# A change to a kernel

A Trainium2 kernel in raw Bass. Each change is traced through the code before it is run; then its result is given, and at the end why.

## The inputs

From the reference program:

~~~python
kernel_name = 'mk_seq_preln_d1_jaxref_r4_89ed1e'
_drawn_inputs = setup_inputs
def setup_inputs(seed: int=0):
    np.random.seed(seed)
    _w = jnp.asarray
    def _L0_attn_setup():
        import jax, jax.numpy as jnp
        import numpy as np
        ALPHA = 1.2
        A = 1.0
        BANDWIDTH = 1.0
        D_INTRINSIC = 2
        SPHERE_RADIUS = 1.0
        NUM_HEADS = 16
        HIDDEN = 256
        HEAD_DIM = HIDDEN // NUM_HEADS
        EPS = 1e-07
        def _l2norm(t):
            n = jnp.sqrt(jnp.sum(t * t, axis=-1, keepdims=True))
            return t / jnp.maximum(n, 1e-12)
        key = jax.random.key(seed)
        k1, k2, k3, k4, k5 = jax.random.split(key, 5)
        B, S = (2, 512)
        scale = 0.02
        return {'x': jax.random.normal(k1, (B, S, HIDDEN), dtype=jnp.float32), 'w_qkv': jax.random.normal(k2, (3 * HIDDEN, HIDDEN), dtype=jnp.float32) * scale, 'b_qkv': jnp.zeros((3 * HIDDEN,), dtype=jnp.float32), 'w_out': jax.random.normal(k3, (HIDDEN, HIDDEN), dtype=jnp.float32) * scale, 'b_out': jnp.zeros((HIDDEN,), dtype=jnp.float32)}
    _L0_attn_in = _L0_attn_setup()
    def _L0_ffn_setup():
        import jax, jax.numpy as jnp
        import numpy as np
        TOP_K = 2
        key = jax.random.key(seed)
        ks = jax.random.split(key, 8)
        B, S, D = (2, 512, 256)
        N_r, N_s = (16, 2)
        u = jax.random.normal(ks[0], (B, S, D), dtype=jnp.float32)
        centroids = jax.random.normal(ks[1], (N_r, D), dtype=jnp.float32)
        expert_biases = jnp.zeros((N_r,), dtype=jnp.float32)
        Wr = jax.random.normal(ks[2], (N_r, D, D), dtype=jnp.float32) * (1.0 / np.sqrt(D))
        br = jax.random.normal(ks[3], (N_r, D), dtype=jnp.float32) * 0.01
        Ws = jax.random.normal(ks[4], (N_s, D, D), dtype=jnp.float32) * (1.0 / np.sqrt(D))
        bs = jax.random.normal(ks[5], (N_s, D), dtype=jnp.float32) * 0.01
        return {'u': u, 'centroids': centroids, 'expert_biases': expert_biases, 'Wr': Wr, 'br': br, 'Ws': Ws, 'bs': bs}
    _L0_ffn_in = _L0_ffn_setup()
    _d = {'L0_attn_x': _L0_attn_in['x'], 'L0_attn_w_qkv': _L0_attn_in['w_qkv'], 'L0_attn_b_qkv': _L0_attn_in['b_qkv'], 'L0_attn_w_out': _L0_attn_in['w_out'], 'L0_attn_b_out': _L0_attn_in['b_out'], 'L0_ffn_centroids': _L0_ffn_in['centroids'], 'L0_ffn_expert_biases': _L0_ffn_in['expert_biases'], 'L0_ffn_Wr': _L0_ffn_in['Wr'], 'L0_ffn_br': _L0_ffn_in['br'], 'L0_ffn_Ws': _L0_ffn_in['Ws'], 'L0_ffn_bs': _L0_ffn_in['bs']}
    _x0 = _d['L0_attn_x']
    _d['L0_attn_x'] = jax.random.normal(jax.random.fold_in(jax.random.key(seed), 1), (2, 2048, 256), dtype=_x0.dtype)
    del _x0
    return _d
def setup_inputs(seed=0):
    import zlib
    import numpy as np
    out = dict(_drawn_inputs(seed))
    spreads = {'L0_attn_b_qkv': (0.0, 0.1),
     'L0_attn_b_out': (0.0, 0.1),
     'L0_ffn_expert_biases': (0.0, 0.8)}
    factors = {'L0_attn_w_qkv': 8.0, 'L0_ffn_br': 8.0, 'L0_ffn_bs': 8.0}
    for name, (base, spread) in spreads.items():
        noise = np.random.default_rng([zlib.crc32(name.encode()), seed]).standard_normal(out[name].shape)
        drawn = base * np.exp(spread * noise) if base else spread * noise
        out[name] = jnp.asarray(drawn.astype(out[name].dtype))
    for name, factor in factors.items():
        out[name] = (out[name] * factor).astype(out[name].dtype)
    return out
~~~

## The kernel

This version passes the check below. Parts that the changes do not touch are left out, as marked.

~~~python
import concourse.bass as bass
from concourse import mybir
from contextlib import ExitStack
def pre_ln_arccos_attention_moe_kernel(nc, x, w_qkv, b_qkv, w_out, b_out, centroids, expert_biases,
                                       Wr, br, Ws, bs, out):
    fp32 = mybir.dt.float32
    bf16 = mybir.dt.bfloat16
    i32 = mybir.dt.int32
    ALU = mybir.AluOpType
    ACT = mybir.ActivationFunctionType
    AX = mybir.AxisListType
    B, S, D = x.shape
    P = 128
    HD = 16
    H = D // HD
    NH = B * H
    KT = S // P
    BT = KT // 2
    NB = 2 * NH
    KC = D // P
    NR = Wr.shape[0]
    NS = Ws.shape[0]
    G = 4
    NG = B * S // (G * P)
    GPB = NG // B
# ... lines 26 to 33 left out
    qk_parts = nc.dram_tensor("qk_parts", (2, 3, NH, HD, S), bf16, kind="Internal").ap()
    head_out = nc.dram_tensor("head_out", (NH, 4, 32, 512), fp32, kind="Internal").ap()
    row_scale = nc.dram_tensor("row_scale", (NH, 4, 512), fp32, kind="Internal").ap()
    v_park = nc.dram_tensor("v_park", (KT, P, D), fp32, kind="Internal").ap()
    NE = NR + 1
    NC = (NE + 1) // 2
    NX = NR + NS
    expert_w = nc.dram_tensor("expert_w", (NC, P, KC, 2 * D), fp32, kind="Internal").ap()
    ctx = ExitStack()
    with ctx:
# ... lines 44 to 50 left out
        V = sb("V", [P, NH, KT, HD], fp32)
# ... lines 52 to 57 left out
        NBIAS = 4 * D + NR
        bias3 = sb("bias3", [3, NBIAS], bf16)
        ones3 = sb("ones3", [3, P], bf16)
# ... lines 61 to 68 left out
        identb = sb("identb", [P, P], bf16)
# ... lines 70 to 73 left out
        def carve(dims, dt=fp32, parts=P):
# ... lines 75 to 80 left out
            assert at[0] <= 2 * BT * S
# ... lines 82 to 88 left out
        psum = pb("psum", [P, 8, 512], fp32)
# ... lines 90 to 92 left out
        w_t = late[:, 0:KC * 3 * D].rearrange("p (k n) -> p k n", k=KC)
# ... lines 94 to 163 left out
        assert TURNS == 2
        def real(k, j):
            return not isinstance(k, int) or 0 <= 2 * G * k + j < NT
        def weight_piece(i):
            bank = banks[i % 2]
            if i < 6:
                return w_t[:, :, i * P:(i + 1) * P], bank[:, 0:KC * P].rearrange("p (k n) -> p k n", k=KC)
# ... lines 171 to 199 left out
        def store_parts(sp, k, m, blocks=range(4)):
            hold(sp, pt0_ok, (2 * k + m) * G + G)
            hold(sp, pt1_ok, (2 * k + m) * G + G)
            for c in blocks:
                for p in range(3):
                    dst = qk_parts[c // 2, p, bass.ds((k // (GPB // 2)) * H + c % 2 * 8, 8), :,
                                   bass.ds((k % (GPB // 2)) * 2 * GT + m * GT, GT)]
                    sp.dma_start(dst, parts_t[m][:, p * 4 + c, :]).then_inc(parts_out[m], 16)
        with nc.Block() as block:
            @block.gpsimd
            def _(pool):
# ... lines 211 to 216 left out
                nc.gpsimd.memset(identb[:, :], 0.0).then_inc(made, 1)
                nc.gpsimd.memset(ones3[:, :], 1.0).then_inc(made, 1)
# ... lines 219 to 223 left out
                for m in (ident, identb):
# ... lines 225 to 258 left out
            def _(sp):
# ... lines 260 to 263 left out
                for a, b, src in ((0, 3 * D, b_qkv), (3 * D, 4 * D, b_out), (4 * D, NBIAS, expert_biases)):
                    sp.dma_start(bias_row[:, a:b], src.rearrange("(a n) -> a n", a=1)).then_inc(b_in, 16)
                for dst, src in ((wo_nat, w_out.rearrange("(c p) d -> p c d", p=P)), (cen_nat, centroids),
                                 (be_rows[0:NR, :], br), (be_rows[NR:NX, :], bs)):
                    sp.dma_start(dst, src).then_inc(e_in, 16)
                sp.wait_ge(bias_ok, 5)
                for i in range(3):
                    sp.dma_start(bias3[i:i + 1, :], bias_part[i]).then_inc(b3_in, 16)
# ... lines 272 to 274 left out
            def _(act):
                for i in range(0, 8, 2):
                    act.wait_ge(w_ps, i + 1)
                    dst, src = weight_piece(i)
                    nc.scalar.activation(dst, src, ACT.Copy).then_inc(w_sb[0], 1)
# ... lines 280 to 328 left out
            def _(dve):
# ... lines 330 to 396 left out
                for i in range(1, 8, 2):
                    dve.wait_ge(w_ps, i + 1)
                    dst, src = weight_piece(i)
                    nc.vector.tensor_copy(dst, src).then_inc(w_sb[1], 1)
# ... lines 401 to 406 left out
            def _(pe):
                pe.wait_ge(made, 11 + NR)
                pe.wait_ge(w_in, 16)
                for i in range(8):
# ... lines 411 to 414 left out
                    for kc in range(KC):
# ... lines 416 to 418 left out
                        elif i == 6:
# ... lines 420 to 437 left out
                def project(k, j):
# ... lines 439 to 444 left out
                    for dst, a, b, done in ((ps_qk[j % 2], 0, 2 * D, qk_ps), (ps_v[j % 2], 2 * D, 3 * D, v_ps)):
                        for c in range(KC):
                            mm = nc.tensor.matmul(dst, xn_t[j // G][:, c, q:q + P], w_t[:, c, a:b],
                                                  start=(c == 0), stop=(c == KC - 1))
                        mm.then_inc(done, 1)
                def parts_rows(k, j):
                    t = 2 * G * k + j
                    pe.wait_ge(low_ok, t + 1)
                    for half, (ok, ps) in enumerate(((pt0_ok, pt0_ps), (pt1_ok, pt1_ps))):
                        wait(pe, ok, t)
                        for b in range(8 * half, 8 + 4 * half):
                            mm = nc.tensor.transpose(ps_pt[half][:, (b - 8 * half) * P:(b - 8 * half + 1) * P],
                                                     parts[j % 4][:, b // 4, b % 4 * P:(b % 4 + 1) * P],
                                                     identb[:, :])
                        mm.then_inc(ps, 1)
# ... lines 460 to 465 left out
                slots(pe, slot)
                pe.wait_ge(b3_in, 48)
        nc.disable_value_cache = True
        ps_sum = banks[0]
        CW = 1024
        PER = S // CW
        ps_cos = [psum[:, 1 + 2 * b:3 + 2 * b, :].rearrange("p a b -> p (a b)") for b in range(2)]
        first = KC * 3 * D
        tk_x = late[:, first:first + D]
        tk_xt = late[:, first + D:first + 2 * D].rearrange("p (k n) -> p k n", k=KC)
        tk_qk = late[:, first + 2 * D:first + 4 * D]
        tk_rest = late[:, first + 4 * D:first + 6 * D]
        tk_parts = late[:, first + 6 * D:first + 9 * D].bitcast(bf16).rearrange("p (a n) -> p a n", a=3)
        tk_rows = late[:, first + 6 * D:first + 9 * D].bitcast(bf16).rearrange("p (a n) -> p a n", a=12)
        tk_v = late[:, first + 9 * D:first + 10 * D]
        assert first + 10 * D == NH // 2 * KT * HD
        late_v = late.rearrange("p (t h d) -> p t h d", t=KT, h=H)
        ps_tv = banks[5]
        ps_tqk = banks[6]
        tk_in = sem("tk_in")
        tk_xn = sem("tk_xn")
        tk_xt_ps = sem("tk_xt_ps")
        tk_xt_ok = sem("tk_xt_ok")
        tk_ps = sem("tk_ps")
        tk_raw = sem("tk_raw")
        tk_sq = sem("tk_sq")
        tk_qn = sem("tk_qn")
        tk_split = sem("tk_split")
        tk_low = sem("tk_low")
        tk_pt_ps = sem("tk_pt_ps")
        tk_pt_ok = sem("tk_pt_ok")
        tk_v_out = sem("tk_v_out")
        tk_out = sem("tk_out")
        tk_step = sem("tk_step")
        v_in = sem("v_in")
        TOKENS = KT
        cos_ps = sem("cos_ps")
        cos_ok = sem("cos_ok")
        square_ok = sem("square_ok")
        first_act = sem("first_act")
        first_pool = sem("first_pool")
        first_log = sem("first_log")
        log_ok = sem("log_ok")
        half_ok = sem("half_ok")
        sums_ok = sem("sums_ok")
        atan_ok = sem("atan_ok")
        log2_ok = sem("log2_ok")
        score_ok = sem("score_ok")
        nc_ok = sem("nc_ok")
        vp_ok = sem("vp_ok")
        sum_ps = sem("sum_ps")
        sum_ok = sem("sum_ok")
        head_stored = sem("head_stored")
# ... lines 519 to 525 stand in the diff
        assert at[0] <= BT * S
        w_ring = [room[:, i * 1024:(i + 1) * 1024].rearrange("p (k n) -> p k n", k=KC) for i in range(3)]
        side_den, side_nrow, side_scl = (room[0:4 * H, i * 512:(i + 1) * 512] for i in range(3))
        side_raw = room[:, 3072:3584].rearrange("p (c n) -> p c n", c=KC)
        side_scale = room[:, 3584:4096].rearrange("p (c n) -> p c n", c=KC)
        side_u = room[:, 3584:4096].rearrange("p (a d) -> p a d", a=2)
        ps_side = banks[5:7]
        ps_misc = banks[7]
        e_nat = rows2
        e_other = u2_t[:, :, :, :].rearrange("p h c n -> p (h c n)").rearrange("p (k n) -> p k n", k=KC)
        e_t = e_other
        cut = [0]
        def small(*dims):
            n = 2
            for d in dims:
                n *= d
            v = small2[:, cut[0]:cut[0] + n]
            cut[0] += n
            return v.rearrange("p (a d) -> p a d", a=2) if dims else v
        s_stat, s_mean = small(6), small(2)
        s_log, s_inv, s_tmp = small(), small(), small()
        s_top, s_sum, s_max = small(), small(), small()
        s_exp, s_eq, s_first, s_left = small(NR), small(NR), small(NR), small(NR)
        NQ = 2 * H + 1
        tk_stat, tk_mean = small2[:, 0:6], small2[:, 6:8]
        tk_sum, tk_inv, tk_tmp = (small2[:, 8 + i * NQ:8 + (i + 1) * NQ] for i in range(3))
        MAGIC = float(0x5f3759df)
        CHUNKS = {2: (0, 4), 3: (4, NC)}
        def halves(m):
            return [(c, h) for c in range(*CHUNKS.get(m, (0, 0))) for h in range(2)]
        en_in = sem("en_in")
        en_sum = sem("en_sum")
        et_ps = sem("et_ps")
        et_ok = sem("et_ok")
        et_out = sem("et_out")
        side_sums = sem("side_sums")
        side_scl_ok = sem("side_scl_ok")
        side_scl_out = sem("side_scl_out")
        side_in = sem("side_in")
        side_attn = sem("side_attn")
        side_y = sem("side_y")
        side_var = sem("side_var")
        side_inv = sem("side_inv")
        side_u_ok = sem("side_u_ok")
        side_u_ps = sem("side_u_ps")
        side_ut = sem("side_ut")
        side_l_ps = sem("side_l_ps")
        side_log = sem("side_log")
        side_l_ok = sem("side_l_ok")
        side_exp = sem("side_exp")
        side_gate = sem("side_gate")
        side_g_ps = sem("side_g_ps")
        side_gt = sem("side_gt")
# ... lines 579 to 589 left out
        def summed(m, beside, piece):
            return beside == "tail" and m in (0, 3) and piece == 1
# ... lines 592 to 600 left out
        assert at[0] <= BT * S
# ... lines 602 to 666 left out
        assert NS == 2 and NR % 4 == 0 and WEIGHTS < SIDE and NR == TOKENS
        def periods(engine, emit):
            for m in range(4):
                emit(0, m, "weights" if m == 3 else "")
            with engine.Fori(1, WEIGHTS - 1) as k:
                for m in range(4):
                    emit(k, m, "weights")
            for m in range(4):
                emit(WEIGHTS - 1, m, "weights")
            with engine.Fori(WEIGHTS, SIDE) as k:
                for m in range(4):
                    emit(k, m, "")
            for m in range(4):
                emit(SIDE, m, "tail")
            with engine.Fori(SIDE + 1, LAST) as k:
                for m in range(4):
                    emit(k, m, "tail")
            for m in range(4):
                emit(LAST, m, "tail")
        def expert(k, m):
            return 0 if isinstance(k, int) and k == 0 else 4 * (k - 1) + m + 1
        def has(k, m):
            return not (isinstance(k, int) and 4 * k + m >= NB)
        def new_token(k, m):
            return not (isinstance(k, int) and (expert(k, m) >= TOKENS or (k == 0 and m < 3)))
        def old_token(k, m):
            return not (isinstance(k, int) and k == 0)
        def starts(k, m):
            return isinstance(k, int) and k == SIDE and m == 0
        def ends(k, m):
            return isinstance(k, int) and 4 * k + m == NB - 1
        with nc.Block() as block:
            @block.sync
            def _(sp):
                def side_chunk(k, c):
                    if c >= 3 or not isinstance(k, int) or k > SIDE:
                        hold(sp, side_e_ok, (k - SIDE) * 2 * NE + (4 * (c - 2) if c >= 3 else (-6, -2, 0)[c]))
                    wide = D if c == NC - 1 else 2 * D
                    sp.dma_start(w_ring[c % 3][:, :, 0:wide], expert_w[c, :, :, 0:wide]).then_inc(side_w[c % 3], 16)
                def side_rows(k):
                    t2 = k - SIDE
                    if not isinstance(k, int) or k > SIDE:
# ... lines 709 to 719 left out
                def side_before(k, m):
                    if m == 0 and isinstance(k, int) and k == SIDE:
                        sp.wait_ge(head_stored, H * 16)
                        sp.wait_ge(et_out, NE * 16)
                        for dst, r in ((side_den, HD), (side_nrow, HD + 1)):
                            sp.dma_start(dst, head_out[0:H, :, r, :].rearrange("h j s -> (h j) s")
# ... lines 726 to 741 left out
                def side_store(k):
                    hold(sp, side_e_ok, (k - SIDE + 1) * 2 * NE)
                    sp.dma_start(out_rows[bass.ds((k - SIDE) * 2 * P, 2 * P), :].rearrange(
# ... lines 745 to 751 left out
                def load_token(t):
                    sp.dma_start(tk_x, x_rows[bass.ds((KT + t) * P, P), :]).then_inc(tk_in, 16)
                def token_after(k, m):
                    t = expert(k, m)
                    if old_token(k, m):
                        hold(sp, tk_pt_ok, t * 2)
                        for c in range(4):
                            for p in range(3):
                                sp.dma_start(qk_parts[c // 2, p, H + c % 2 * 8:H + c % 2 * 8 + 8, :, bass.ds((t - 1) * P, P)],
                                             tk_rows[:, p * 4 + c, :]).then_inc(tk_out, 16)
                    if new_token(k, m):
# ... lines 763 to 770 left out
                def emit(k, m, beside):
                    n = 4 * k + m
                    if beside == "tail":
                        side_before(k, m)
                    if beside == "weights":
                        if isinstance(k, int) and k == 0:
                            for e, dst in enumerate((e_nat[:, :, :], e_other)):
                                sp.dma_start(dst, Ws[e].rearrange("(c p) d -> p c d", p=P)).then_inc(en_in, 16)
# ... lines 779 to 781 left out
                    if beside == "weights" and not old_token(k, m) and new_token(k, m):
                        load_token(0)
                    if ends(k, m):
# ... lines 785 to 788 left out
                        for dst, row in sum_rows:
                            for own, q in sum_halves:
                                sp.dma_start(dst[own:own + 4 * (H - 1), :],
# ... lines 792 to 805 left out
                    else:
# ... lines 807 to 810 left out
                        if ends(k, m):
                            for dst, row in sum_rows:
                                for own, q in sum_halves:
                                    sp.dma_start(dst[own + 4 * (H - 1):own + 4 * H, :], evac[row:P:32, q]).then_inc(t_sums, 16)
                            sp.dma_start(raw[P - HD:P, KC - 1, :], evac[0:HD, :]).then_inc(raw_in, 16)
                    if beside == "weights":
                        hold(sp, et_ok, expert(k, m) + 1)
                        if isinstance(k, int) and k == 0:
                            dst = expert_w[NC - 1, :, :, 0:D]
                        else:
                            dst = expert_w[bass.ds(2 * (k - 1) + m // 2, 1), :, :, m % 2 * D:(m % 2 + 1) * D].rearrange(
                                "o p k n -> (o p) k n")
                        sp.dma_start(dst, e_t).then_inc(et_out, 16)
                    if beside == "weights":
                        token_after(k, m)
                    if beside == "tail" and not ends(k, m):
# ... lines 827 to 835 left out
            def _(pe):
                def cosines(dst, m, i, q0, n):
                    buf = m // 2 % 2
                    keys = (m % 2 * BT + i) * P
                    return nc.tensor.matmul(dst, stacks[:, 1, buf, keys:keys + P],
                                            stacks[:, 0, buf, q0:q0 + n], start=True, stop=True)
                def pieces(m, i, first):
                    for j in range(PER):
                        wait(pe, cos_ok, first + j - 1)
                        for q in range(0, CW, 512):
                            mm = cosines(ps_cos[j % 2][:, q:q + 512], m, i, j * CW + q, 512)
                        mm.then_inc(cos_ps, 1)
# ... lines 848 to 851 left out
                def add(k, m, i):
                    piece = [a <= i < b for a, b in (LAST_PIECES if ends(k, m) else EXP_PIECES)].index(True)
                    pe.wait_ge(vp_ok, (4 * k + m) * len(EXP_PIECES) + piece + 1)
                    if m % 2 == 0 and i == 0:
                        wait(pe, sum_ok, 2 * k + m // 2)
                    for j in range(4):
                        mm = nc.tensor.matmul(ps_sum[32 * j:32 * j + 32, :], vp[:, i, :],
                                              X[:, m % 2, i, j * 512:(j + 1) * 512],
                                              start=(m % 2 == 0 and i == 0), stop=(m % 2 == 1 and i == BT - 1),
                                              tile_position=(0, 32 * j))
                    mm.then_inc(sum_ps, 1)
                def side_chunk(k, c, h):
                    if h == 0:
                        pe.wait_ge(side_w[c % 3], ((k - SIDE) * 3 + c // 3 + 1) * 16)
                    wide = D if c == NC - 1 else 2 * D
                    wait(pe, side_e_ok, (k - SIDE) * 2 * NE + (4 * c + 2 * h - 2 if c else h - 1))
                    dst = ps_side[h][:, 0:wide]
                    for kc in range(KC):
                        mm = nc.tensor.matmul(dst, u2_t[:, h, kc, :], w_ring[c % 3][:, kc, 0:wide],
                                              start=(kc == 0), stop=(kc == KC - 1 and wide == 2 * D))
                    if wide == D:
                        mm = nc.tensor.matmul(dst, gate2_t[:, h, :], be_rows[:, :], start=False, stop=True)
                    mm.then_inc(side_e_ps, 1)
                def side_work(k, m):
                    t2 = k - SIDE
                    if m == 0:
                        pe.wait_ge(side_attn, t2 + 1)
                        for h in range(2):
                            dst = ps_misc[:, h * D:(h + 1) * D]
                            for c in range(KC):
                                nc.tensor.matmul(dst, side_raw[:, c, h * P:(h + 1) * P], wo_t[:, c, :],
                                                 start=(c == 0), stop=False)
                            mm = nc.tensor.matmul(dst, ones3[:, :], bias3[:, 3 * D:4 * D], start=False, stop=True)
                        mm.then_inc(side_y, 1)
                    if m == 1:
                        pe.wait_ge(side_u_ok, (t2 + 1) * 2)
                        for h in range(2):
                            for c in range(KC):
                                mm = nc.tensor.transpose(ps_misc[:, (h * KC + c) * P:(h * KC + c + 1) * P],
                                                         side_u[:, h, c * P:(c + 1) * P], ident[:, :])
                        mm.then_inc(side_u_ps, 1)
                        pe.wait_ge(side_ut, t2 + 1)
                        for h in range(2):
                            dst = ps_misc[:, h * NR:(h + 1) * NR]
                            for c in range(KC):
                                nc.tensor.matmul(dst, u2_t[:, h, c, :], cen_t[:, c, :], start=(c == 0), stop=False)
                            mm = nc.tensor.matmul(dst, ones3[:, :], bias3[:, 4 * D:NBIAS], start=False, stop=True)
                        mm.then_inc(side_l_ps, 1)
                    if m == 2:
                        pe.wait_ge(side_gate, t2 + 1)
                        for h in range(2):
                            mm = nc.tensor.transpose(ps_misc[0:NX, h * P:(h + 1) * P], gate2[:, h, :], ident[:, :])
# ... lines 904 to 935 stand in the diff
                    else:
                        pe.wait_ge(en_in, (expert(k, m) + 2) * 16)
                    for kc in range(KC):
                        for oc in range(KC):
                            mm = nc.tensor.transpose(ps_misc[:, (kc * KC + oc) * P:(kc * KC + oc + 1) * P],
                                                     e_nat[:, oc, kc * P:(kc + 1) * P], ident[:, :])
                    mm.then_inc(et_ps, 1)
                def emit(k, m, beside):
                    todo = halves(m) if beside == "tail" else []
                    if ends(k, m):
                        side_work(k, m)
                        for c, h in todo:
                            side_chunk(k, c, h)
                        todo = []
                    if m % 2 == 0 and has(k, m + 2):
                        pe.wait_ge(stack_in, (2 * k + m // 2 + 1) * LOADS)
                    if has(k, m + 1):
                        mult(k, m + 1, 0)
                    for i in range(BT):
                        add(k, m, i)
                    if has(k, m + 1):
                        for i in range(1, BT):
                            mult(k, m + 1, i)
                    if has(k, m + 2):
                        clip(k, m + 2, 0)
                    if beside == "tail" and not starts(k, m) and not ends(k, m):
                        side_work(k, m)
# ... lines 963 to 972 stand in the diff
                        side_chunk(k, c, h)
                    if beside == "weights":
                        weights(k, m)
                    if starts(k, m):
                        side_work(k, m)
                pe.wait_ge(first_in, LOADS)
                for i in range(BT):
                    clip(0, 0, i)
                for i in range(EARLY):
                    clip(0, 1, i)
                for i in range(BT):
                    mult(0, 0, i)
                for i in range(EARLY, BT):
                    clip(0, 1, i)
                periods(pe, emit)
            @block.vector
            def _(dve):
                def clip(k, m, i):
                    n = 4 * k + m
                    first = clips(n, i) - PER
                    wait(dve, sum_ps, (n - 2) * BT + i + 1)
                    for j in range(PER):
                        dve.wait_ge(cos_ps, first + j + 1)
                        nc.vector.tensor_scalar(X[:, m % 2, i, j * CW:(j + 1) * CW], ps_cos[j % 2],
                                                -CLIP, CLIP, ALU.max, ALU.min).then_inc(cos_ok, 1)
                def mult(k, m, i):
                    n = 4 * k + m
                    first = mults(n, i) - PER
                    for piece, (a, b) in enumerate(HALF_PIECES):
                        if i == a:
                            dve.wait_ge(half_ok, n * len(HALF_PIECES) + piece + 1)
                    for j in range(PER):
                        dve.wait_ge(cos_ps, first + j + 1)
                        part = X[:, m % 2, i, j * CW:(j + 1) * CW]
                        nc.vector.tensor_tensor(part, ps_cos[j % 2], part, ALU.mult).then_inc(cos_ok, 1)
                def values(k, m, piece, beside):
                    n = 4 * k + m
                    a, b = (LAST_PIECES if ends(k, m) else EXP_PIECES)[piece]
                    dve.wait_ge(score_ok, n * len(EXP_PIECES) + piece + 1)
                    if not ends(k, m) and summed(m, beside, piece):
                        dve.sem_inc(sums_ok, 1)
                    elif not ends(k, m):
                        nc.vector.reduce_sum(ncol[:, a:b], X[:, m % 2, a:b, :], AX.X).then_inc(sums_ok, 1)
                        dve.wait_ge(sums_ok, n * len(EXP_PIECES) + piece + 1)
                    wait(dve, sum_ps, (n - 1) * BT + b)
                    nc.vector.reciprocal(vp[:, a:b, HD:HD + 1].rearrange("p t o -> p (t o)"), ncol[:, a:b]).then_inc(nc_ok, 1)
                    dve.wait_ge(nc_ok, n * len(EXP_PIECES) + piece + 1)
                    if beside == "tail":
                        dve.wait_ge(v_in, 16)
                        own_v = late_v[:, m % 2 * BT + a:m % 2 * BT + b, bass.ds(2 * (k - SIDE) + m // 2, 1), :].rearrange(
                            "p t o d -> p t (o d)")
                    else:
# ... lines 1025 to 1038 left out
                def side_residual(k):
                    t2 = k - SIDE
# ... lines 1041 to 1051 left out
                def side_normal(k):
                    t2 = k - SIDE
# ... lines 1054 to 1072 left out
                def side_choose(k):
                    t2 = k - SIDE
# ... lines 1075 to 1092 left out
                def side_gather(k, c, h):
                    t2 = k - SIDE
                    dve.wait_ge(side_e_ps, t2 * 2 * NC + 2 * c + h + 1)
                    if c == NC - 1:
                        nc.vector.tensor_tensor(rows2[:, h, :], ps_side[h][:, 0:D], rows2[:, h, :],
                                                ALU.add).then_inc(side_e_ok, 1)
                        return
                    for e in (2 * c, 2 * c + 1):
                        nc.vector.scalar_tensor_tensor(rows2[:, h, :], ps_side[h][:, e % 2 * D:(e % 2 + 1) * D],
                                                       gate2[:, h, e:e + 1], rows2[:, h, :],
                                                       ALU.mult, ALU.add).then_inc(side_e_ok, 1)
                        dve.wait_ge(side_e_ok, t2 * 2 * NE + 4 * c + 2 * h + e % 2 + 1)
                def side_work(k, m):
                    if m == 0:
                        side_residual(k)
                    if m == 1:
                        side_normal(k)
                    if m == 2:
                        side_choose(k)
                TOKEN_STEPS, FEWER = 19, 1
                taken = [0]
                def tie(ins, apart=False):
                    taken[0] = taken[0] + 1
                    ins.then_inc(tk_step, 1)
                    if apart:
                        hold(dve, tk_step, taken[0])
                    else:
                        dve.wait_ge(tk_step, taken[0])
                def token_norms(k, m):
                    t = expert(k, m)
                    before, now = old_token(k, m), new_token(k, m)
                    taken[0] = t * TOKEN_STEPS - FEWER if before else 0
                    if now:
                        dve.wait_ge(tk_in, (t + 1) * 16)
                        tie(nc.vector.bn_stats(tk_stat, tk_x), True)
                        tie(nc.vector.bn_aggr(tk_mean, tk_stat))
                        tie(nc.vector.tensor_scalar(tk_sum[:, 2 * H:NQ], tk_mean[:, 1:2], LN_EPS, None, ALU.add))
                    if before:
                        dve.wait_ge(tk_sq, t)
                        tie(nc.vector.reduce_sum(tk_sum[:, 0:2 * H], tk_rest.rearrange("p (h d) -> p h d", d=HD), AX.X))
                    a, b = 0 if before else 2 * H, NQ if now else 2 * H
                    own, inv, tmp = tk_sum[:, a:b], tk_inv[:, a:b], tk_tmp[:, a:b]
                    tie(nc.vector.tensor_scalar_max(own, own, TINY * TINY))
                    tie(nc.vector.tensor_single_scalar(tmp.bitcast(i32), own.bitcast(i32), 1, ALU.logical_shift_right))
                    tie(nc.vector.tensor_scalar(inv.bitcast(i32), tmp.bitcast(i32), -1.0, MAGIC, ALU.mult, ALU.add))
                    for _ in range(3):
                        tie(nc.vector.tensor_tensor(tmp, inv, inv, ALU.mult))
                        tie(nc.vector.tensor_tensor(tmp, tmp, own, ALU.mult))
                        tie(nc.vector.tensor_scalar(tmp, tmp, -0.5, 1.5, ALU.mult, ALU.add))
                        tie(nc.vector.tensor_tensor(inv, inv, tmp, ALU.mult))
                    if before:
                        nc.vector.tensor_tensor(tk_qk.rearrange("p (h d) -> p h d", d=HD),
                                                tk_qk.rearrange("p (h d) -> p h d", d=HD),
                                                tk_inv[:, 0:2 * H].unsqueeze(2).broadcast_to([P, 2 * H, HD]),
                                                ALU.mult).then_inc(tk_qn, 1)
# ... lines 1148 to 1164 stand in the diff
                        return
                    dve.wait_ge(tk_ps, t + 1)
                    wait(dve, tk_low, t)
                    nc.vector.tensor_copy(tk_qk, ps_tqk).then_inc(tk_raw, 1)
                    wait(dve, tk_v_out, t * 16)
                    nc.vector.tensor_copy(tk_v, ps_tv[:, D:2 * D]).then_inc(tk_raw, 1)
                def weights(k, m):
                    shared = isinstance(k, int) and k == 0
                    if shared:
                        dve.wait_ge(en_in, 32)
                        nc.vector.tensor_tensor(e_nat[:, :, :], e_nat[:, :, :], e_other, ALU.add).then_inc(en_sum, 1)
                    dve.wait_ge(et_ps, expert(k, m) + 1)
                    wait(dve, et_out, expert(k, m) * 16)
                    nc.vector.tensor_scalar(e_t, ps_misc.rearrange("p (k n) -> p k n", k=KC),
                                            1.0 / NS if shared else 1.0, None, ALU.mult).then_inc(et_ok, 1)
                def emit(k, m, beside):
                    todo = halves(m) if beside == "tail" else []
                    if ends(k, m):
                        for c, h in todo:
                            side_gather(k, c, h)
                        todo = []
                    for piece in range(len(LAST_PIECES if ends(k, m) else EXP_PIECES)):
                        values(k, m, piece, beside)
                    if has(k, m + 1):
                        for i in range(BT):
                            mult(k, m + 1, i)
                    if m % 2 == 1:
                        head = 2 * k + m // 2
                        dve.wait_ge(sum_ps, (head + 1) * KT)
                        wait(dve, head_stored, head * 16)
                        nc.vector.tensor_copy(evac[:, :], ps_sum).then_inc(sum_ok, 1)
                    if beside == "tail" and not starts(k, m):
                        if m == 0:
                            steps[0] = SCALE_STEPS + (k - SIDE) * PAIR_STEPS
                        side_work(k, m)
                    if starts(k, m):
                        side_scales()
                        assert steps[0] == SCALE_STEPS
                    if beside == "weights":
                        token_norms(k, m)
# ... lines 1205 to 1212 stand in the diff
                            side_gather(k, c, h)
                    for c, h in todo[BT:]:
                        side_gather(k, c, h)
                    if beside == "weights":
                        weights(k, m)
                    if starts(k, m):
                        side_work(k, m)
                    if beside == "tail" and m == 3 and isinstance(k, int) and k == SIDE:
                        assert steps[0] == SCALE_STEPS + PAIR_STEPS
                for i in range(BT):
                    clip(0, 0, i)
                for m in range(2):
                    dve.wait_ge(parts_out[m], TURNS * 192 + 1)
                for i in range(EARLY):
                    clip(0, 1, i)
                for i in range(BT):
                    mult(0, 0, i)
                for i in range(EARLY, BT):
                    clip(0, 1, i)
                periods(dve, emit)
            @block.gpsimd
            def _(pool):
                def square(k, m, i):
                    pool.wait_ge(cos_ok, clips(4 * k + m, i))
                    own = X[:, m % 2, i, :]
                    nc.gpsimd.tensor_tensor(own, own, own, ALU.mult).then_inc(square_ok, 1)
                def token_parts(t):
                    hold(pool, tk_qn, t)
                    hold(pool, tk_out, (t - 1) * 192 + 1)
                    nc.gpsimd.tensor_copy(tk_parts[:, 0, :], tk_qk).then_inc(tk_split, 1)
                    hold(pool, tk_split, 3 * t - 2)
                    nc.gpsimd.tensor_tensor(tk_rest, tk_qk, tk_parts[:, 0, :], ALU.subtract).then_inc(tk_split, 1)
                    hold(pool, tk_split, 3 * t - 1)
                    nc.gpsimd.tensor_copy(tk_parts[:, 1, :], tk_rest).then_inc(tk_split, 1)
                    hold(pool, tk_split, 3 * t)
                    nc.gpsimd.tensor_tensor(tk_parts[:, 2, :], tk_rest, tk_parts[:, 1, :], ALU.subtract).then_inc(tk_low, 1)
                def emit(k, m, beside):
                    if beside == "weights" and old_token(k, m):
                        token_parts(expert(k, m))
                    if has(k, m + 2):
                        for i in range(BT):
                            square(k, m + 2, i)
                    if beside == "weights" and new_token(k, m):
                        t = expert(k, m)
                        pool.wait_ge(tk_raw, t * 2 + 1)
                        nc.gpsimd.tensor_tensor(tk_rest, tk_qk, tk_qk, ALU.mult).then_inc(tk_sq, 1)
                for i in POOL_FIRST:
                    pool.wait_ge(cos_ok, clips(0, i))
                    own = X[:, 0, i, :]
                    nc.gpsimd.tensor_tensor(own, own, own, ALU.mult).then_inc(first_pool, 1)
                for i in range(BT):
                    square(0, 1, i)
                periods(pool, emit)
            @block.scalar
            def _(act):
# ... lines 1268 to 1290 left out
                def scores(k, m, beside):
# ... lines 1292 to 1305 left out
                    for piece, (a, b) in enumerate(EXP_PIECES):
                        if summed(m, beside, piece):
# ... lines 1308 to 1315 left out
                def emit(k, m, beside):
                    scores(k, m, beside)
                    if beside == "tail" and m == 1:
                        act.wait_ge(side_var, (k - SIDE + 1) * 2)
                        nc.scalar.activation(s_log, s_mean[:, :, 1], ACT.Ln, bias=eps_c).then_inc(side_log, 1)
                        act.wait_ge(side_log, k - SIDE + 1)
                        nc.scalar.activation(s_inv, s_log, ACT.Exp, scale=-0.5).then_inc(side_inv, 1)
                    if beside == "tail" and m == 2:
                        act.wait_ge(side_l_ok, k - SIDE + 1)
# ... lines 1325 to 1384 left out
        with nc.Block() as block:
# ... lines 1386 to 1417 left out
            def _(sp):
# ... lines 1419 to 1430 left out
                for i, part in enumerate((0, 1, 2, 0, 1, 0)):
# ... lines 1432 to 1438 left out
                sp.wait_ge(side_out, KT // 2 * 16)
# ... lines 1440 to 1456 left out
            def _(pe):
# ... lines 1458 to 1460 left out
                for c in range(KC):
                    for a in range(2):
                        mm = nc.tensor.matmul(ps_scale[c][:, a * 256:(a + 1) * 256], sel[:, 2 * c + a, :], scl,
                                              start=True, stop=True)
                    mm.then_inc(sb_ps, 1)
                pe.wait_ge(t_in, NC * 16)
                def y(k, j):
# ... lines 1468 to 1470 left out
                    for c in range(KC):
                        mm = nc.tensor.matmul(ps_y[:, 0:D], attn[:, c, j * P:(j + 1) * P], wo_t[:, c, :],
                                              start=(c == 0), stop=(c == KC - 1))
                    mm.then_inc(y_ps, 1)
                def u_rows(k, j):
# ... lines 1476 to 1478 left out
                    for c in range(KC):
                        mm = nc.tensor.transpose(ps_u[:, c * P:(c + 1) * P], u[:, c * P:(c + 1) * P], ident[:, :])
                    mm.then_inc(u_ps, 1)
                def logits(k, j):
# ... lines 1483 to 1487 left out
                    nc.tensor.matmul(ps_l, ones3[:, :], bias3[:, 4 * D:NBIAS], start=False, stop=True).then_inc(l_ps, 1)
                def gates(k, j):
# ... lines 1490 to 1492 left out
                    nc.tensor.transpose(ps_gt[0:6 * NX, 0:P], gate_p[j % 2].rearrange("p a e -> p (a e)"),
                                        identb[:, :]).then_inc(g_ps, 1)
                def experts(k, j, c):
                    wait(pe, e_ok, (k * G + j) * STEPS + (-4, -2, -1, 2, 4, 6, 8, 10, 12)[c])
                    wide = 2 * D if c < NR // 2 else D
                    dst = ps_e[c % 3][:, 0:wide]
                    for kc in range(KC):
                        mm = nc.tensor.matmul(dst, u_t[j % 2][:, kc, :], we_t[c][:, kc, :],
                                              start=(kc == 0), stop=(kc == KC - 1 and wide == 2 * D))
                    if wide == D:
                        pe.wait_ge(gt_ok, k * G + j + 1)
                        pe.wait_ge(be_in, 96)
                        mm = nc.tensor.matmul(dst, gate_t[j % 2], be_stack, start=False, stop=True)
                    mm.then_inc(e_ps, 1)
# ... lines 1507 to 1691 left out
def kernel(**inputs):
# ... lines 1693 to 1702 left out
    for i, (shape, dtype) in enumerate(_OUTS):
# ... lines 1704 to 1708 left out
~~~

## The check

Each version is built for the chip and then run in the instruction-level simulator with its race detector on. The run must end, and the outputs must be finite and agree with the reference within bounds. A version can fail by a data race, a semaphore race, a deadlock, NaN or inf, wrong values, a read of memory that it has not written, or a refusal by the build. The simulator fills memory that was never written with NaN and refuses most reads of bytes that still belong to an earlier tile.

## Change 1, to the kernel above

~~~diff
--- before.py
+++ after.py
@@ -519,7 +519,7 @@
         LOADS = 11 * 16
         LAST = NB // 4 - 1
         SIDE = (LAST + 1) // 2
-        assert B == 2 and LAST + 1 - SIDE == KT // 2
+        assert KC == 2 and B == 2 and LAST + 1 - SIDE == KT // 2
         room = V[:, 0:H, :, :].rearrange("p a b c -> p (a b c)")
         at[0] = 0
         we_t = [carve([KC, D if c == NC - 1 else 2 * D]) for c in range(NC)]
@@ -904,32 +904,39 @@
                         mm.then_inc(side_g_ps, 1)
                     if m == 3:
                         pe.wait_ge(side_gt, t2 + 1)
-                def token_rows(k, m):
+                def token_step(k, m, i):
                     t = expert(k, m)
-                    if old_token(k, m):
-                        pe.wait_ge(tk_low, t)
-                        for half, dst in enumerate((ps_tqk.bitcast(bf16), ps_tv[:, D:2 * D].bitcast(bf16))):
-                            for b in range(8 * half, 8 + 4 * half):
-                                mm = nc.tensor.transpose(dst[:, (b - 8 * half) * P:(b - 8 * half + 1) * P],
-                                                         tk_parts[:, b // 4, b % 4 * P:(b % 4 + 1) * P], identb[:, :])
-                            mm.then_inc(tk_pt_ps, 1)
-                    if new_token(k, m):
+                    before, now = old_token(k, m), new_token(k, m)
+                    if now and i == 2:
                         pe.wait_ge(tk_xn, t + 1)
                         for c in range(KC):
                             mm = nc.tensor.transpose(ps_tv[:, c * P:(c + 1) * P], tk_x[:, c * P:(c + 1) * P], ident[:, :])
                         mm.then_inc(tk_xt_ps, 1)
-                def token_project(k, m):
-                    t = expert(k, m)
-                    if not new_token(k, m):
-                        return
-                    pe.wait_ge(tk_xt_ok, t + 1)
-                    if old_token(k, m):
-                        pe.wait_ge(tk_pt_ok, t * 2)
-                    for dst, a, b in ((ps_tqk, 0, 2 * D), (ps_tv[:, D:2 * D], 2 * D, 3 * D)):
+                    if before and i in (3, 4):
+                        half = i - 3
+                        if half == 0:
+                            pe.wait_ge(tk_low, t)
+                        dst = (ps_tqk.bitcast(bf16), ps_tv[:, D:2 * D].bitcast(bf16))[half]
+                        for b in range(8 * half, 8 + 4 * half):
+                            mm = nc.tensor.transpose(dst[:, (b - 8 * half) * P:(b - 8 * half + 1) * P],
+                                                     tk_parts[:, b // 4, b % 4 * P:(b % 4 + 1) * P], identb[:, :])
+                        mm.then_inc(tk_pt_ps, 1)
+                    if now and i == 5:
+                        pe.wait_ge(tk_xt_ok, t + 1)
+                        if before:
+                            pe.wait_ge(tk_pt_ok, t * 2 - 1)
+                        nc.tensor.matmul(ps_tqk, tk_xt[:, 0, :], w_t[:, 0, 0:2 * D], start=True, stop=False)
+                    if now and i == 6:
+                        nc.tensor.matmul(ps_tqk, tk_xt[:, 1, :], w_t[:, 1, 0:2 * D], start=False, stop=False)
+                        nc.tensor.matmul(ps_tqk, ones3[:, :], bias3[:, 0:2 * D], start=False, stop=True)
+                    if now and i == 7:
+                        if before:
+                            pe.wait_ge(tk_pt_ok, t * 2)
+                        dst = ps_tv[:, D:2 * D]
                         for c in range(KC):
-                            nc.tensor.matmul(dst, tk_xt[:, c, :], w_t[:, c, a:b], start=(c == 0), stop=False)
-                        mm = nc.tensor.matmul(dst, ones3[:, :], bias3[:, a:b], start=False, stop=True)
-                    mm.then_inc(tk_ps, 1)
+                            nc.tensor.matmul(dst, tk_xt[:, c, :], w_t[:, c, 2 * D:3 * D], start=(c == 0), stop=False)
+                        mm = nc.tensor.matmul(dst, ones3[:, :], bias3[:, 2 * D:3 * D], start=False, stop=True)
+                        mm.then_inc(tk_ps, 1)
                 def weights(k, m):
                     if isinstance(k, int) and k == 0:
                         pe.wait_ge(en_sum, 1)
@@ -963,10 +970,8 @@
                     for i in range(BT):
                         if i and has(k, m + 2):
                             clip(k, m + 2, i)
-                        if beside == "weights" and i == 3:
-                            token_rows(k, m)
-                        if beside == "weights" and i == 6:
-                            token_project(k, m)
+                        if beside == "weights":
+                            token_step(k, m, i)
                         for c, h in todo[i:i + 1]:
                             side_chunk(k, c, h)
                     for c, h in todo[BT:]:
@@ -1148,17 +1153,19 @@
                     if now:
                         nc.vector.tensor_scalar(tk_x, tk_x, tk_mean[:, 0:1], tk_inv[:, 2 * H:NQ], ALU.subtract,
                                                 ALU.mult).then_inc(tk_xn, 1)
-                def token_rows(k, m):
+                def token_rows(k, m, i):
                     t = expert(k, m)
-                    if old_token(k, m):
-                        dve.wait_ge(tk_pt_ps, t * 2)
-                        for half, src in enumerate((ps_tqk.bitcast(bf16), ps_tv[:, D:2 * D].bitcast(bf16))):
-                            n = 8 - 4 * half
-                            nc.vector.tensor_copy(tk_rows[:, 8 * half:8 * half + n, :],
-                                                  src.rearrange("p (c n) -> p c n", c=n)).then_inc(tk_pt_ok, 1)
-                    if new_token(k, m):
+                    if i == 3 and new_token(k, m):
                         dve.wait_ge(tk_xt_ps, t + 1)
                         nc.vector.tensor_copy(tk_xt, ps_tv[:, 0:D].rearrange("p (k n) -> p k n", k=KC)).then_inc(tk_xt_ok, 1)
+                    if i in (4, 5) and old_token(k, m):
+                        half = i - 4
+                        if half == 0:
+                            dve.wait_ge(tk_pt_ps, t * 2)
+                        src = (ps_tqk.bitcast(bf16), ps_tv[:, D:2 * D].bitcast(bf16))[half]
+                        n = 8 - 4 * half
+                        nc.vector.tensor_copy(tk_rows[:, 8 * half:8 * half + n, :],
+                                              src.rearrange("p (c n) -> p c n", c=n)).then_inc(tk_pt_ok, 1)
                 def token_raw(k, m):
                     t = expert(k, m)
                     if not new_token(k, m):
@@ -1205,8 +1212,8 @@
                     for i in range(BT):
                         if has(k, m + 2):
                             clip(k, m + 2, i)
-                        if beside == "weights" and i == 4:
-                            token_rows(k, m)
+                        if beside == "weights":
+                            token_rows(k, m, i)
                         if beside == "weights" and i == 7:
                             token_raw(k, m)
                         for c, h in todo[i:i + 1]:
~~~

### Trace

1. The hunks, in order.
 - The assert gains `KC == 2`. D = 256 and P = 128 give KC = 2.
 - PE `token_rows` and `token_project` become `token_step(k, m, i)`. It touches `ps_tv` (bank 5), `ps_tqk` (bank 6), `tk_xn`, `tk_xt_ps`, `tk_low`, `tk_pt_ps`, `tk_xt_ok`, `tk_pt_ok` and `tk_ps`.
 - The PE loop calls `token_step` at every i, after `clip(k, m + 2, i)`.
 - DVE `token_rows` takes i: the `tk_xt` copy at 3, the row copies at 4 and 5.
 - The DVE loop calls it at every i, after its clip.

2. Constants. NH = 32, NB = 64, KT = 16, BT = 8, PER = 2, LAST = 15, SIDE = 8. With 16 tokens, the token periods run from k=0, m=3 (t=0) to k=4, m=3 (t=16, old only). `has(k, m + 2)` holds in all of them, so every i has a clip on both engines except i=0 on PE, whose clip is issued earlier. The new asserted condition is true.

3. Is any operand illegal? The transposes keep their dtypes: bf16 with `identb`, fp32 with `ident`. `ps_tqk` is 512 fp32 columns, one whole bank. `tk_xt[:, 0, :]` and `w_t[:, 0, 0:2 * D]` are the c=0 slices of the old loop. `ones3` and `bias3` have K=3 as before. No space is added, and nothing here is refused.

4. Accumulation in bank 6 now spans i=5 and i=6: `start=True, stop=False`, then two matmuls with `start=False`. Between them PE issues clip(6) into `ps_cos`, banks 1 to 4. The Trainium skill's PSUM page says a first matmul clears bits only in its own bank's zero region, so banks 1 to 4 leave bank 6's bits alone. The sum is x·W plus bias, as before.

5. The first trip, k=1, m=0, t=1, checked for deadlock.
 - PE i=2 waits `tk_xn` ≥ 2, which DVE's `token_norms` supplies before its clip loop; PE has already issued the mults DVE needs.
 - PE i=3 waits `tk_low` ≥ 1, from Pool after `tk_qn`, also in the norms.
 - DVE i=3 waits `tk_xt_ps` ≥ 2, from PE i=2.
 - DVE i=4 waits `tk_pt_ps` ≥ 2, from PE i=4, where PE needs only DVE clips through 3.
 - PE i=5 waits `tk_xt_ok` ≥ 2 (DVE i=3) and `tk_pt_ok` ≥ 1 (DVE i=4).
 - PE i=7 waits `tk_pt_ok` ≥ 2 (DVE i=5), and DVE i=7 waits `tk_ps` ≥ 2.
 No cycle appears.

6. The ends. At t=0, `before` is false: on PE only i=2, 5, 6 and 7 act, and `tk_ps` reaches 1. At t=16, `now` is false: only the transposes of i=3, 4 and copies of i=4, 5 act; `tk_pt_ps` ends at 32. Middle, t=8: `tk_pt_ok` enters at 14, PE i=5 asks for 15 and i=7 for 16. Each semaphore has one incrementing engine, so no wait has two possible sources.

7. `tk_rows` aliases `tk_parts`. Half 0 writes 8·128 bf16 columns, which are parts 0 and 1; half 1 is part 2. Could the half-0 copy overwrite something PE still transposes? DVE waits `tk_pt_ps` ≥ `t * 2` first, after both transpose groups, which closes this. SP's `hold(sp, tk_pt_ok, t * 2)` covers its reads.

8. Are the prior contents of the banks consumed? PE i=2 writes bank 5 after `tk_xn` ≥ t+1, which DVE raises after the previous token's `token_raw`. Half 0 in bank 6 follows `tk_low` ≥ t, which descends from `tk_qn` in that same later DVE work. Both are ordered. The bank 6 matmul at i=5 follows `tk_pt_ok` ≥ 2t−1, so half 0 has been read.

9. Now bank 5 within a period. PE i=2 writes `ps_tv[:, 0:D]`, bytes 0 to 1023. DVE i=3 reads them: `nc.vector.tensor_copy(tk_xt, ps_tv[:, 0:D]...)`. PE i=4, half 1, writes `ps_tv[:, D:2 * D].bitcast(bf16)`: four 128-column bf16 transposes, bytes 1024 to 2047 of the same bank, all partitions. Does anything hold that write until the copy ends? The only wait in the half branch is `if half == 0: pe.wait_ge(tk_low, t)`. The `tk_xt_ok` wait stands at i=5, later.

10. Could the clips supply the order? PE clip(4) uses `wait(pe, cos_ok, first + j - 1)`. At j=0 this requires the last-but-one piece, clip(3) j=0; at j=1 it requires clip(3) j=1 consumed. DVE's order is clip(3) j=0, clip(3) j=1, the `tk_xt` copy, then clip(4). The strongest fact PE holds before half 1 is that clip(3) j=1 finished, and the copy comes after that. DVE clip(4) is not required until PE clip(5). So the copy and the half-1 transposes are unordered.

11. Did the removed arrangement have this exposure? There PE wrote both halves and the x transposes at i=3, and DVE read at i=4 after its clip(4), which needed PE clip(4) issued after all of them; the projection waited on `tk_xt_ok` and `tk_pt_ok`. Bank 5 was fully ordered. Moving half 1 behind the x transposes opened the gap.

12. Does the difference in columns save it? The PSUM page says that a TensorE write and a VectorE read in one bank and quadrant collide even on disjoint columns, and that the guard must be by bank and quadrant. In time they lie close: after clip(3) j=1, DVE copies 256 fp32 elements from PSUM, about 0.4 µs by the VectorE page's formula, while PE runs two 512-column matmuls, about 0.43 µs warm, then the transposes. The gap is near zero and rests on no semaphore.

13. The remaining access: DVE i=5 reads bank 5 half 1, and PE's v matmuls at i=7 wait `tk_pt_ok` ≥ 2t. That closes. The next period's i=2 is behind `tk_xn`.

14. Weighing: values, waits and operands hold. One fault stands, from t=1 through t=15: PE's half-1 transposes into bank 5 against DVE's `tk_xt` copy out of bank 5, without an ordering wait. The doubt is whether disjoint columns are reported when the times barely miss. The forecast is a PSUM bank conflict reported as a data race.

Verdict before the run: it fails with a data race (chance of passing: 30 in 100).

### Result

The version failed with a data race.

~~~text
PsumBankConflict: PSUM bank conflict (core 0): PE WRITE(psum) and the earlier DVE READ(psum) both use PSUM bank 5, partitions 0-31, and nothing orders them: the earlier instruction is DVE instruction #446 and engine PE is only synchronized with DVE instructions through #445.
Prior Instruction I-14932 : DVE TensorCopy wait:S[tk_xt_ps]>=R[DVE_tmp_14929] out=[dt.float32@V_set+5888:[[8192, 128], [1, 256]]] in=[dt.float32@psum_set+2560:[[4096, 128], [1, 256]]]  update:S[tk_xt_ok]++1
Current Instruction I-4777 :  PE Matmult out=[dt.bfloat16@psum_set+5632:[[8192, 128], [1, 128]]] in=[dt.bfloat16@identb_set:[[128, 128], [1, 128]], dt.bfloat16@V_set+15360:[[16384, 128], [1, 128]]] start_tensor_calc=True stop_tensor_calc=True is_transpose=True tile_size=(128, 128) tile_position=(0, 0) 
~~~

## Trying a fix

Steps 9 and 10 found this fault. The PE output at bf16 offset 5632 is half 1 in `ps_tv`; DVE #446, reading from fp32 offset 2560, is the `tk_xt` copy, and PE knows DVE only through #445. Half 1 needs `tk_xt_ok` ≥ t+1 when a new token exists.

~~~diff
--- before.py
+++ after.py
@@ -917,4 +917,6 @@
                         if half == 0:
                             pe.wait_ge(tk_low, t)
+                        elif now:
+                            pe.wait_ge(tk_xt_ok, t + 1)
                         dst = (ps_tqk.bitcast(bf16), ps_tv[:, D:2 * D].bitcast(bf16))[half]
                         for b in range(8 * half, 8 + 4 * half):
~~~

The wait puts the half-1 write after the `tk_xt` copy. DVE reaches that copy with PE's i=2 transposes and clip 3, both already issued, so no cycle arises. The guard spares t=16, where `tk_xt_ok` stays at 16. Bank 6 and the later bank 5 accesses already have waits. The remaining risk is a second fault around the left-out SP lines that reload `tk_x`, which this one may have hidden; that risk looks small. Chance of passing: 91 in 100.

The patched version passed the check.

The run confirms that, with half 1 behind the `tk_xt` copy, the check finds no other fault; it was in the simulator, not on a chip. The patch cures the fault: PE really waits before it writes. It gives up the overlap of that copy with half 1's transposes; the spread over the trips stays. From t=1 on the `tk_xt_ok` wait at i=5 repeats the new one; at t=0 half 1 does not run. No other printed place needs mending.

## Why change 1 failed

The rule is the message's and that of the Trainium skill's page on PSUM: accesses by two engines need an order per bank and quadrant, not per address. Before the change all bank 5 transposes were issued at i=3, and DVE read only after its clip 4, whose matmuls followed them on PE.

The page measured TensorE writes against VectorE reads at disjoint columns raising `PSUM_COLLISION`, so on a chip the two must not overlap in time; this pair on a chip: not run.

The trace in hindsight. Steps 9 and 10 decided it, and they hold.

Step 10 rested partly on PE's `clip`, which is left out; the printed `pieces` carries the `cos_ok` wait, and the result bears it out. The result settles step 14's doubt: the disjoint columns were reported, and the message names the missing order, not a time. Steps 5 to 8 and 13 opened no further fault: the patched version keeps the lines they cover, adds one wait, and passes.

To carry over. When transposes or matmuls that share a PSUM bank and quadrant are spread over several loop trips, check for each one that it is ordered against every access by another engine to that bank and quadrant, even at other columns. Its own wait or an earlier one on its engine may give the order after an earlier access; a wait that stands a trip after the write does not.
